# A change to a kernel

A Trainium2 kernel in raw Bass. Each change is traced through the code before it is run; then its result is given, and at the end why.

## The inputs

From the reference program:

~~~python
kernel_name = 'mk_perceiver_d2_seqx_r8_442a14'
~~~

The reference program's inputs, by name, type and shape:

~~~text
x: float32 [64, 32, 512]
ctx_4096: float32 [64, 257, 512]
L0_xattn_Wq: float32 [1536, 512]
L0_xattn_Wk: float32 [384, 512]
L0_xattn_Wv: float32 [384, 512]
L0_xattn_Wo: float32 [512, 1536]
L0_attn_wq: float32 [512, 512]
L0_attn_wk: float32 [512, 128]
L0_attn_wv: float32 [512, 128]
L0_attn_wo: float32 [512, 512]
L0_ffn_weight: float32 [512, 512]
L0_ffn_bias: float32 [512]
L0_ffn_lora_A: float32 [3, 16, 512]
L0_ffn_lora_B: float32 [3, 512, 16]
L0_ffn_lora_start_indices: int32 [4]
L1_xattn_conv_w: float32 [1, 2, 7]
L1_xattn_bn_gamma: float32 [1]
L1_xattn_bn_beta: float32 [1]
L1_attn_w_qkv: float32 [768, 512]
L1_attn_b_qkv: float32 [768]
L1_attn_w_o: float32 [512, 256]
L1_attn_b_o: float32 [512]
L1_ffn_W: float32 [512, 512]
L1_ffn_mask: bool [512, 512]
~~~

## The kernel

This version passes the check below. Parts that the changes do not touch are left out, as marked.

~~~python
from contextlib import ExitStack
import numpy as np
import concourse.bass as bass
from concourse import mybir
F32 = mybir.dt.float32
I32 = mybir.dt.int32
U8 = mybir.dt.uint8
ALU = mybir.AluOpType
ACT = mybir.ActivationFunctionType
AX = mybir.AxisListType
P = 128
B, L, D = 64, 32, 512
CTX = 257
DC = D // P
TB = P // L
NT = B // TB
EPS = 1e-5
KVH, G, HD = 4, 4, 96
KW = KVH * HD
# ... lines 20 to 26 stand in the diff
K_ROWS = [(0, 0, 96), (1, 64, 96), (1, 0, 64), (2, 0, 64), (3, 0, 96), (2, 64, 96)]
PARTS = [(0, 0, 0, 96, 0), (1, 0, 96, 128, 64), (1, 1, 0, 64, 0), (2, 1, 64, 128, 0), (3, 2, 0, 96, 0),
         (2, 2, 96, 128, 64)]
LANES = 4
AKVH, AG, AD = 8, 4, 16
# ... lines 32 to 37 left out
EH, EW = 8, 256
def wait(eng, sem, value):
    if not isinstance(value, int) or value > 0:
        eng.wait_ge(sem, value)
def build_program(nc, a):
    ctx = ExitStack()
    with ctx:
        def sb(name, shape, dt=F32):
            return ctx.enter_context(nc.sbuf_tensor(name, shape, dt))
        def sem(name):
            return ctx.enter_context(nc.semaphore(name))
        X = sb("X", [P, NT * D])
        mask = sb("mask", [P, DC, B * L], U8)
        ident = sb("ident", [P, P])
        neghalf = sb("neghalf", [P, 1])
        early = {k: sb(k, shape) for k, shape in (
            ("w_qkv", [P, DC, AQ + 2 * AKV]), ("w_o", [P, AG, D]), ("w_ffn", [P, DC, D]), ("loraA", [P, DC, NLR]),
            ("cos", [P, AD]), ("sin", [P, AD]),
            ("causal", [P, L]),
# ... lines 57 to 61 left out
        n1 = norm_sems(sem, "n1")
        qkv_filled = sem("l0_qkv_filled")
        ps = ctx.enter_context(nc.psum_tensor("psLane", [P, LANES, 1024], F32))
        def x_tile(t):
            return X[:, bass.ts(t, D)]
        phase_a(nc, a, X, mask, ident, neghalf, x_tile, ps, early, early_in, n1, qkv_filled)
        phase_rest(nc, a, X, mask, ident, neghalf, x_tile, ps, early, early_in, n1, qkv_filled)
def phase_a(nc, a, X, mask, ident, neghalf, x_tile, ps, early, early_in, n1, qkv_filled):
    ctx = ExitStack()
    with ctx:
        def sb(name, shape, dt=F32):
            return ctx.enter_context(nc.sbuf_tensor(name, shape, dt))
        def sem(name):
            return ctx.enter_context(nc.semaphore(name))
        WqT = sb("WqT", [P, DC, NKT * G * P])
        WkT = sb("WkT", [P, DC, KW])
        WvT = sb("WvT", [P, DC, KW])
        WoT = sb("WoT", [P, NKT * G, D])
        clast = sb("clast", [P, DC, B])
        hid = sb("hid", [P, TB, DC, S])
        xn = sb("xn", [P, D])
        xnT = sb("xnT", [P, DC, P])
        QT = sb("QT", [HD, KVH, TB, G * L])
# ... lines 85 to 93 stand in the diff
        top = [sb(f"top{k}", [P, DC, 8]) for k in range(3)]
        top_last = sb("top_last", [P, DC, 8])
        gate = sb("gate", [P, 1])
        rmax = sb("rmax", [P, KVH])
        nmax = sb("nmax", [P, KVH])
# ... lines 99 to 111 left out
        vlast_dram = nc.dram_tensor("vlast_dram", [B, KW], F32, kind="Internal").ap()
        banks = ps[:].rearrange("p u (b n) -> p (u b) n", b=2)
        psKV, psS, psPT, psO, psM = banks[:, 0:2], banks[:, 2:4], banks[:, 4:6], banks[:, 6], banks[:, 7]
        small0 = {"stats": stats[:].unsqueeze(1), "mv": mv[:].unsqueeze(1), "veps": veps[:].unsqueeze(1),
                  "rstd": rstd[:].unsqueeze(1)}
        xn0 = xn[:].unsqueeze(1)
# ... lines 118 to 128 left out
        zero_done = sem("zero_done")
        vlast_filled = sem("vlast_filled")
        vlast_evac = sem("vlast_evac")
        vlast_out = sem("vlast_out")
        vtail_in = sem("vtail_in")
        kv_filled = sem("kv_filled")
        kv_evac = sem("kv_evac")
        s_filled = sem("s_filled")
# ... lines 137 to 142 stand in the diff
        recip_done = sem("recip_done")
        o_evac = sem("o_evac")
        m_filled = sem("m_filled")
        m_evac = sem("m_evac")
        topk_step = sem("topk_step")
# ... lines 148 to 150 left out
        xn_ready = sem("xn_ready")
# ... lines 152 to 159 left out
        def m_ot(t, j):
            return 6 * t + 1 + j if j < TB - 1 else 6 * (t + 1) - 1 - (1 if isinstance(t, int) and t == NT - 1 else 0)
# ... lines 162 to 165 left out
        def over_tiles(eng, body):
            body(0, True, False)
            with eng.Fori(1, NT - 1) as t:
                body(t, False, False)
            body(NT - 1, False, True)
        block = ctx.enter_context(nc.Block())
        @block.sync
        def _(sp):
            sp.dma_start(ident[:], a["ident"]).then_inc(const_in, 16)
# ... lines 175 to 183 left out
                sp.dma_start(hid[:, j, :, 0:CTX], a["ctxT"][j]).then_inc(ctx_in[j], 16)
            sp.dma_start(shifted, a["shifted"]).then_inc(table_in, 16)
            sp.dma_start(taps[:], a["taps"].rearrange("(o n) -> o n", o=1).to_broadcast([P, 2 * TAPS])).then_inc(table_in, 16)
            sp.dma_start(batches[:], a["batches"]).then_inc(table_in, 16)
            sp.dma_start(chosen[:], a["chosen"]).then_inc(table_in, 16)
# ... lines 189 to 205 stand in the diff
                    for k, name in (("w_qkv", "w_qkv0"), ("w_o", "w_o0"), ("w_ffn", "w_ffn0"), ("loraA", "loraA"),
                                    ("cos", "cos"), ("sin", "sin"), ("causal", "causal"), ("block16", "block16"),
                                    ("jmask", "jmask")):
                        sp.dma_start(early[k][:], a[name]).then_inc(early_in, 16)
                    return
                for j in range(TB):
                    sp.wait_ge(kv_filled, kv(t, 5 * j + 4) + 1)
                    sp.wait_ge(topk_step, 8 * (TB * t + j) + 2)
                    sp.dma_start(hid[:, j, :, 0:CTX], a["ctxT"][TB * (t + 1) + j]).then_inc(ctx_in[j], 16)
                load_tail(t + 1)
            over_tiles(sp, body)
        @block.gpsimd
        def _(pool):
# ... lines 219 to 233 stand in the diff
        def _(pe):
            def next_bank(t, n):
                wait(pe, kv_evac, kv(t, n) - 1)
                return psKV[:, kv_bank(t, n), :]
            def xt(t):
                pe.wait_ge(xn_ready, t + 1)
                wait(pe, m_evac, m_xt(t))
                for c in range(DC):
                    mm = pe.transpose(psM[:, P * c:P * c + P], xn[:, P * c:P * c + P], ident[:])
                mm.then_inc(m_filled, 1)
            def v_latents(t):
                out = next_bank(t - 1, 20)
                pe.wait_ge(m_evac, m_xt(t) + 1)
                for c in range(DC):
                    mm = pe.matmul(out[:, 0:KW], xnT[:, c, :], WvT[:, c, :], start=(c == 0), stop=(c == DC - 1))
# ... lines 249 to 257 left out
            def k_part(t, j, k):
# ... lines 259 to 262 left out
                for c in range(DC):
                    mm = pe.matmul(out[:, 0:S], WkT[:, c, P * k:P * k + P], hid[:, j, c, :],
                                   start=(c == 0), stop=(c == DC - 1))
                mm.then_inc(kv_filled, 1)
            def v_part(t, j, s):
                out = next_bank(t, 5 * j + 3 + s)
                for c in range(DC):
                    mm = pe.matmul(out[:, 0:KW], hid[:, j, c, P * s:P * s + P], WvT[:, c, :],
                                   start=(c == 0), stop=(c == DC - 1))
                mm.then_inc(kv_filled, 1)
            def scores(t, j, h):
                b = TB * t + j
                wait(pe, exp_done, 4 * b + 2 * h)
                if h == 0:
                    pe.wait_ge(kv_evac, kv(t, 5 * j + 2) + 1)
                for g in (2 * h, 2 * h + 1):
                    mm = pe.matmul(psS[:, g % 2, 0:S], QT[:, g, j, :], KT[:, j % 2, g, :], start=True, stop=True)
                mm.then_inc(s_filled, 1)
            def turn_probs(t, j, g):
# ... lines 282 to 303 stand in the diff
            def next_qkv():
                pe.wait_ge(kv_evac, kv(NT - 1, 19) + 1)
                pe.wait_ge(n1["xnT"], 1)
                pe.wait_ge(early_in, 16 * EARLY_LOADS)
                self_qkv(pe, psKV[:, 0], psKV[:, 1], xnT, early["w_qkv"]).then_inc(qkv_filled, 1)
            def turn_out(t, j):
                if isinstance(t, int) and (t, j) == (NT - 1, TB - 1):
                    pe.wait_ge(n1["xnT"], 1)
                pe.wait_ge(m_evac, m_ot(t, j))
                pe.wait_ge(o_evac, TB * t + j + 1)
                for k in range(NKT):
                    mm = pe.transpose(psM[:, P * k:P * k + P], O[:, P * k:P * k + P], ident[:])
# ... lines 316 to 324 left out
            for c in range(DC):
                mm = pe.matmul(psS[0:B, 0, 0:KW], clast[:, c, :], WvT[:, c, :], start=(c == 0), stop=(c == DC - 1))
# ... lines 327 to 331 left out
            def body(t, first, last):
                k_part(t, 0, 0)
                k_part(t, 0, 1)
                if not first:
# ... lines 336 to 339 left out
                if first:
# ... lines 341 to 346 left out
                for j in range(TB):
# ... lines 348 to 358 left out
                    if j == TB - 1:
                        next_turn() if last else xt(t + 1)
# ... lines 361 to 374 left out
                    else:
                        if not last:
                            v_latents(t + 1)
                        values(t, j, 1)
                        if not last:
# ... lines 380 to 382 left out
                        if last:
# ... lines 384 to 389 left out
                if first:
                    pe.wait_ge(wo_in, 16)
            over_tiles(pe, body)
            turn_out(NT - 1, TB - 1)
            project(NT - 1)
        @block.scalar
        def _(act):
            def evac_k(t, j, k):
                act.wait_ge(kv_filled, kv(t, 5 * j + k) + 1)
                if k == 0:
                    wait(act, s_filled, 2 * (TB * t + j) - 2)
                for g, tile, lo, hi, at in PARTS:
                    if tile == k:
                        ins = act.activation(KT[at:at + hi - lo, j % 2, g, :], psKV[lo:hi, kv_bank(t, 5 * j + k), 0:S],
                                             ACT.Copy)
                ins.then_inc(kv_evac, 1)
            def evac_v(t, j, s):
                act.wait_ge(kv_filled, kv(t, 5 * j + 3 + s) + 1)
                if s == 0:
# ... lines 409 to 415 stand in the diff
                wait(act, s_filled, 2 * TB * t)
                act.wait_ge(kv_filled, kv(t - 1, 21 + k) + 1)
                src = psKV[:, kv_bank(t - 1, 21 + k), :].rearrange("p (r j q) -> p r j q", r=G, j=TB)
                for g, tile, lo, hi, at in PARTS:
                    if tile == k:
                        ins = act.activation(QT[at:at + hi - lo, g].rearrange("p j (r q) -> p r j q", r=G), src[lo:hi],
                                             ACT.Copy)
                ins.then_inc(kv_evac, 1)
            def exps(t, j, h):
                b = TB * t + j
                act.wait_ge(nmax_ready, 2 * b + h + 1)
                wait(act, pt_filled, 4 * b + 2 * h - 2)
                if h == 0:
                    wait(act, recip_done, b - 1)
                for g in (2 * h, 2 * h + 1):
                    act.activation(probs[:, g, :], psS[:, g % 2, 0:S], ACT.Exp, bias=nmax[:, g:g + 1],
                                   scale=XSCALE, accum_out=rsum[:, j % 2, g:g + 1]).then_inc(exp_done, 1)
            def evac_probs(t, j, g):
# ... lines 434 to 443 stand in the diff
            def body(t, first, last):
                for k in range(NKT):
                    evac_k(t, 0, k)
                evac_v(t, 0, 0)
                evac_v(t, 0, 1)
                if first:
                    for k in range(NKT):
                        evac_q(0, k)
                for j in range(TB):
                    exps(t, j, 0)
                    if j < TB - 1:
                        evac_k(t, j + 1, 0)
                        evac_k(t, j + 1, 1)
                    else:
                        evac_v(t, j, 1)
                    evac_probs(t, j, 0)
                    evac_probs(t, j, 1)
                    if last and j == TB - 1:
                        act.wait_ge(n1["xt"], 1)
                        act.activation(xnT[:].rearrange("p c q -> p (c q)"), psM, ACT.Copy).then_inc(n1["xnT"], 1)
                    exps(t, j, 1)
                    if j < TB - 2:
                        evac_k(t, j + 1, 2)
                        evac_v(t, j + 1, 0)
                        evac_probs(t, j, 2)
                        evac_probs(t, j, 3)
                        evac_v(t, j + 1, 1)
                    elif j == TB - 2:
                        evac_k(t, j + 1, 2)
                        evac_probs(t, j, 2)
                        evac_probs(t, j, 3)
                        evac_v(t, j + 1, 0)
                    else:
                        if not last:
                            evac_v_latents(t + 1)
                            evac_q(t + 1, 0)
                        evac_probs(t, j, 2)
                        evac_probs(t, j, 3)
                        if not last:
                            evac_q(t + 1, 1)
                            evac_q(t + 1, 2)
            over_tiles(act, body)
        @block.vector
        def _(dve):
            def norm_stats(t):
                wait(dve, xn_ready, t)
                dve.bn_stats(stats[:], x_tile(t)).then_inc(stats_done, 1)
                dve.wait_ge(stats_done, 2 * t + 1)
                wait(dve, rstd_ready, t)
# ... lines 493 to 496 left out
            def norm(t):
                dve.wait_ge(rstd_ready, t + 1)
                wait(dve, m_filled, m_xt(t - 1) + 1 if not (isinstance(t, int) and t == 0) else 0)
                dve.tensor_scalar(xn[:], x_tile(t), mv[:, 0:1], rstd[:, 0:1], ALU.subtract, ALU.mult)\
                   .then_inc(xn_ready, 1)
            def next_stats():
                def before():
                    dve.wait_ge(xn_ready, NT)
                    dve.wait_ge(topk_step, 8 * (TB * (NT - 1) + 1) + 2)
                tile_stats(dve, n1, 0, 0, x_tile(0), small0, gate, before)
            def next_rows():
                dve.wait_ge(m_filled, m_xt(NT - 1) + 1)
                norm_rows(dve, n1, 0, 0, x_tile(0), small0, xn0)
            def evac_xt(t):
                wait(dve, kv_filled, kv(t - 1, 20))
                dve.wait_ge(m_filled, m_xt(t) + 1)
                dve.tensor_copy(xnT[:].rearrange("p c q -> p (c q)"), psM)
                dve.tensor_copy(hid[:, :, :, CTX:S], psM.rearrange("p (c j q) -> p j c q", c=DC, j=TB))\
                   .then_inc(m_evac, 1)
            def row_max(t, j, h):
                b = TB * t + j
                dve.wait_ge(s_filled, 2 * b + h + 1)
                wait(dve, nmax_ready, 2 * b + h)
                dve.tensor_reduce(rmax[:, 2 * h:2 * h + 2], psS[:, :, 0:S], AX.X, ALU.max).then_inc(rmax_done, 1)
                dve.wait_ge(rmax_done, 2 * b + h + 1)
                wait(dve, exp_done, 4 * b + 2 * h - 2)
                dve.tensor_scalar(nmax[:, 2 * h:2 * h + 2], rmax[:, 2 * h:2 * h + 2], -XSCALE, None, ALU.mult)\
                   .then_inc(nmax_ready, 1)
            def evac_out(t, j):
                b = TB * t + j
                dve.wait_ge(exp_done, 4 * b + 4)
                wait(dve, o_evac, b)
                dve.reciprocal(rinv[:], rsum[:, j % 2, :]).then_inc(recip_done, 1)
                dve.wait_ge(recip_done, b + 1)
                dve.wait_ge(av_done, 4 * b + 4)
                wait(dve, m_filled, m_ot(t, j) if j else m_ot(t, 0) - 1)
                dve.tensor_tensor(O[:].rearrange("p (g d) -> p g d", g=KVH),
                                  psO[:, 0:KW].rearrange("p (g d) -> p g d", g=KVH),
                                  rinv[:].unsqueeze(2).to_broadcast([P, KVH, HD]), ALU.mult).then_inc(o_evac, 1)
            def evac_ot(t, j):
                dve.wait_ge(m_filled, m_ot(t, j) + 1)
                dve.tensor_copy(OT[:, :, :, j, :], psM[:, 0:KW].rearrange("p (k r q) -> p k r q", k=NKT, r=G))\
# ... lines 539 to 542 left out
            def topk(t, j, step):
                b = TB * t + j
                if step in (1, 2, 3, 4, 5, 7):
                    wait(dve, topk_step, 8 * b + step - 1)
# ... lines 547 to 550 left out
                if step in (1, 3, 5):
                    for c in range(DC):
                        ins = dve.max(top[step // 2][:, c, :], src[:, c, :] if step == 1 else work[:, c, :])
                elif step in (2, 4, 7):
                    picked = {2: top[0], 4: top[1], 7: top_last}[step]
                    for c in range(DC):
                        ins = dve.match_replace(work[:, c, :], picked[:, c, :],
                                                src[:, c, :] if step == 2 else work[:, c, :], GONE)
                elif step == 6:
                    dve.wait_ge(topk_step, 8 * b + 5)
                    ins = dve.tensor_copy(top_last[:, :, 0:4], top[2][:, :, 0:4])
                else:
                    dve.wait_ge(topk_step, 8 * b + 7)
                    ins = dve.tensor_scalar(mask[:, :, bass.ts(b, L)], work[:, :, 0:L], GONE, None, ALU.is_le)
                ins.then_inc(topk_step, 1)
# ... lines 566 to 576 left out
            def build_bands():
                band = early["band"]
                for tap in range(TAPS):
                    for ch in range(2):
                        w = taps[:, TAPS * ch + tap:TAPS * ch + tap + 1]
                        src = shifted[:, tap:tap + 3 * P]
                        if tap == 0:
                            ins = dve.tensor_scalar(band[:, ch], src, w, None, ALU.mult)
                        else:
                            dve.wait_ge(band_step, 2 * (tap - 1) + ch + 1)
                            ins = dve.scalar_tensor_tensor(out=band[:, ch], in0=src, scalar=w, in1=band[:, ch],
                                                           op0=ALU.mult, op1=ALU.add)
                        ins.then_inc(band_step, 1)
                dve.wait_ge(band_step, 2 * TAPS)
            dve.wait_ge(x0_in, 16)
            norm_stats(0)
            norm(0)
            evac_xt(0)
# ... lines 595 to 601 stand in the diff
                if not first:
                    evac_out(t - 1, TB - 1)
                    evac_ot(t - 1, TB - 1)
                    add_projected(t - 1)
                for j in range(TB):
                    if j:
                        evac_out(t, j - 1)
                    row_max(t, j, 0)
                    topk(t, j, 1)
                    if j:
                        evac_ot(t, j - 1)
                    if j == TB - 1 and not last:
                        evac_xt(t + 1)
                    topk(t, j, 2)
                    if j == 1:
                        next_stats() if last else norm_stats(t + 1)
                    if j == 2:
                        next_rows() if last else norm(t + 1)
                    row_max(t, j, 1)
                    if j == TB - 1 and last:
                        topk(t, j, 3)
                        evac_out(t, j)
                        topk(t, j, 4)
                        evac_ot(t, j)
                    for step in range(5 if j == TB - 1 and last else 3, 9):
                        topk(t, j, step)
            over_tiles(dve, body)
            add_projected(NT - 1)
def phase_rest(nc, a, X, mask, ident, neghalf, x_tile, ps, early, early_in, n1, qkv_filled):
    ctx = ExitStack()
    with ctx:
        def sb(name, shape, dt=F32):
            return ctx.enter_context(nc.sbuf_tensor(name, shape, dt))
        posT = sb("posT", [P, DC, NT * P])
        Y = sb("Y", [P, DC, 2, 2, B])
# ... lines 637 to 645 left out
        late = {k: sb(f"{k}1", shape, dt) for k, shape, dt in (
            ("w_o", [P, EW // P, D], F32), ("w_ffn", [P, DC, D], F32),
            ("ffn_mask", [P, DC, D], U8), ("b_qk", [P, 4], F32), ("b_v", [P, EW], F32), ("b_o", [P, D], F32),
            ("keep", [P, 2, L], F32))}
        late["w_qkv"] = early["w_qkv"]
        late_in = ctx.enter_context(nc.semaphore("late_in"))
        layer0(nc, a, X, mask, ident, neghalf, x_tile, ps, bufs, early, n1, qkv_filled, affine, late, late_in)
        mix_gates(nc, neghalf, ps, Y, ones, blend, early["band"], affine, late, late_in)
        layer1(nc, a, X, mask, ident, neghalf, x_tile, ps, bufs, blend, late)
# ... lines 655 to 665 left out
def norm_rstd(pool, n, t, u, small, neghalf):
    pool.wait_ge(n["veps"], t + 1)
    pool.tensor_tensor(small["rstd"][:, u], small["veps"][:, u], neghalf[:], ALU.pow).then_inc(n["rstd"], 1)
def norm_rows(dve, n, t, u, x, small, xn):
    dve.wait_ge(n["rstd"], t + 1)
    dve.tensor_scalar(xn[:, u], x, small["mv"][:, u, 0:1], small["rstd"][:, u, 0:1],
                      ALU.subtract, ALU.mult).then_inc(n["xn"], 1)
# ... lines 673 to 676 left out
        mm = pe.matmul(high[:, 0:2 * AKV], xnT[:, c], w_qkv[:, c, AQ:], start=(c == 0), stop=(c == DC - 1))
    return mm
def norm_turn(pe, n, t, u, xn, out, ident):
    pe.wait_ge(n["xn"], t + 1)
    for c in range(DC):
        mm = pe.transpose(out[:, P * c:P * c + P], xn[:, u, P * c:P * c + P], ident[:])
# ... lines 683 to 703 left out
def over_lanes(eng, slots, starts, stages):
# ... lines 705 to 708 left out
    first = sorted((opening[t] + x, t, n) for n, x in enumerate(slot) for t in range(2 * LANES) if t + x < 2 * LANES)
    last = sorted((closing[t + LANES - NT] + x, t, n) for n, x in enumerate(slot) for t in range(NT - LANES, NT)
# ... lines 711 to 718 left out
def layer0(nc, a, X, mask, ident, neghalf, x_tile, ps, bufs, early, n1, qkv_filled, affine, late, late_in):
    posT, Y, lanes, xn, xnT, small, jmask, ones = bufs
    ctx = ExitStack()
    with ctx:
        def sb(name, shape, dt=F32):
            return ctx.enter_context(nc.sbuf_tensor(name, shape, dt))
        def sem(name):
            return ctx.enter_context(nc.semaphore(name))
# ... lines 727 to 730 left out
        QT = sb("lane_QT", [P, LANES, TB, P])
# ... lines 732 to 734 left out
        zero_done = sem("l0_zero_done")
# ... lines 736 to 750 left out
        probs = lambda u: lanes[:, u, 1]
# ... lines 752 to 760 left out
        def _(sp):
            row = lambda x, n: x.rearrange("(o n) -> o n", o=1).to_broadcast([P, n])
            sp.dma_start(loraB[BIAS_ROW:BIAS_ROW + 1, :], a["ffn_bias"].rearrange("(o n) -> o n", o=1)).then_inc(w_in, 16)
            sp.wait_ge(zero_done, 3)
# ... lines 765 to 771 left out
            sp.wait_ge(s["qkv_filled"], NT)
            sp.dma_start(late["w_qkv"][:], a["w_qkv1"]).then_inc(late_in, 16)
        @block.gpsimd
        def _(pool):
            def clear_v(part, us):
                pool.memset(Vd[:, us], 0.0).then_inc(zero_done, 1)
                pool.wait_ge(zero_done, 1 + part)
                for j in range(TB):
                    wait(pool, ones_done, TB * part + j)
                    pool.memset(Vd[L * j:L * j + L, us, :, j, AD:AD + 1], 1.0).then_inc(ones_done, 1)
                pool.wait_ge(ones_done, TB * (part + 1))
            def clear_rest():
                clear_v(1, slice(1, LANES))
                pool.memset(loraB[0:BIAS_ROW, :], 0.0).then_inc(zero_done, 1)
                pool.wait_ge(zero_done, 3)
                pool.memset(lora_t[0:BIAS_ROW], 0.0).then_inc(zero_done, 1)
                pool.wait_ge(zero_done, 4)
                pool.memset(lora_t[BIAS_ROW:BIAS_ROW + 1], 1.0).then_inc(zero_done, 1)
                pool.wait_ge(zero_done, 5)
# ... lines 791 to 816 left out
        def _(pe):
            def first_turn(t, u):
                wait(pe, n3["xnT"], t - LANES + 1)
                norm_turn(pe, n1, t, u, xn, high(u), ident)
            def qkv(t, u):
                pe.wait_ge(n1["xnT"], t + 1)
                wait(pe, s["ffn_added"], t - LANES + 1)
# ... lines 824 to 830 left out
            def scores(t, u):
                pe.wait_ge(s["qt_ready"], t + 1)
                pe.wait_ge(s["kd_ready"], t + 1)
                for j in range(TB):
                    for a in range(2):
                        lo, at = 64 * a, 512 * a + P * j
# ... lines 837 to 839 left out
            def turn_probs(t, u):
# ... lines 841 to 843 left out
                mm.then_inc(s["pt_filled"], 1)
            def values(t, u):
                pe.wait_ge(s["pt_ready"], t + 1)
                w = TB * (AD + 1)
                for g in range(AKVH):
                    at = 512 * (g // 4) + w * (g % 4)
# ... lines 850 to 869 left out
            def lora_up(t, u):
                if isinstance(t, int) and t == 0:
                    pe.wait_ge(w_in, 32)
                    pe.wait_ge(zero_done, 5)
# ... lines 874 to 881 left out
        def _(act):
            def evac_xnT(n):
                def stage(t, u):
                    act.wait_ge(n["xt"], t + 1)
                    act.activation(xnT[:, u].rearrange("p c q -> p (c q)"), high(u), ACT.Copy).then_inc(n["xnT"], 1)
                return stage
            def spread_v(t, u):
# ... lines 889 to 891 left out
                for j in range(TB):
                    rows = slice(L * j, L * j + L)
                    ins = act.activation(Vd[rows, u, :, j, 0:AD],
                                         high(u)[rows, AKV:2 * AKV].rearrange("p (g d) -> p g d", g=AKVH), ACT.Copy)
                ins.then_inc(s["v_spread"], 1)
            def evac_q(t, u):
                act.wait_ge(s["qk_turned"], t + 1)
                act.activation(QT[:, u].rearrange("p j (r q) -> p r j q", r=AG),
                               low(u).rearrange("p (r j q) -> p r j q", r=AG, j=TB), ACT.Copy).then_inc(s["qt_ready"], 1)
            def exps(t, u):
                act.wait_ge(s["s_shifted"], t + 1)
                for a in range(2):
                    ins = act.activation(probs(u)[:, 512 * a:512 * a + 512].rearrange("p (g j k) -> p j g k", g=4, j=TB),
                                         sm(u)[:, 512 * a:512 * a + 512].rearrange("p (j g k) -> p j g k", j=TB, g=4),
                                         ACT.Exp, scale=ASCALE)
                ins.then_inc(s["p_ready"], 1)
            def evac_pt(t, u):
                act.wait_ge(s["p_ready"], t + 1)
                act.wait_ge(s["pt_filled"], t + 1)
                act.activation(pT(u), ps[:, u, :], ACT.Copy).then_inc(s["pt_ready"], 1)
            def evac_ot(t, u):
                act.wait_ge(s["ot_filled"], t + 1)
                act.activation(OT(u).rearrange("p r (j q) -> p j r q", j=TB),
                               high(u).rearrange("p (j r q) -> p j r q", j=TB, r=AG), ACT.Copy).then_inc(s["ot_ready"], 1)
# ... lines 916 to 922 left out
        def _(dve):
# ... lines 924 to 929 left out
            def rope(t, u):
                dve.wait_ge(s["qkv_filled"], t + 1)
                wait(dve, s["crucial_reduced"], t - LANES + 1)
                wait(dve, s["rest_reduced"], t - LANES + 1)
# ... lines 934 to 938 left out
                for h in range(2):
                    ins = dve.tensor_tensor(dst[:, :, half * h:half * h + half], src[:, :, half * (1 - h):half * (2 - h)],
                                            sin[:, half * h:half * h + half].unsqueeze(1).to_broadcast([P, QKH, half]),
                                            ALU.mult)
                ins.then_inc(s["rope_terms"], 1)
# ... lines 944 to 949 left out
            def mask_scores(t, u):
                dve.wait_ge(s["s_filled"], t + 1)
                v = sm(u).rearrange("p (n k) -> p n k", k=L)
                dve.tensor_tensor(v, ps[:, u, :].rearrange("p (n k) -> p n k", k=L),
                                  causal[:].unsqueeze(1).to_broadcast([P, 32, L]), ALU.add).then_inc(s["s_masked"], 1)
                dve.wait_ge(s["s_masked"], t + 1)
                dve.tensor_reduce(small["rmax"][:, u], v, AX.X, ALU.max).then_inc(s["max_done"], 1)
            def normalise(t, u):
# ... lines 958 to 964 left out
                for h in range(2):
                    ins = dve.tensor_tensor(dst[:, h], src[:, h, :, :, 0:AD],
                                            rinv[:, h].unsqueeze(3).to_broadcast([P, 4, TB, AD]), ALU.mult)
                ins.then_inc(s["o_ready"], 1)
# ... lines 969 to 971 left out
            def lora_mask(t, u):
                dve.wait_ge(s["lora_filled"], t + 1)
                if isinstance(t, int) and t == 0:
                    dve.wait_ge(zero_done, 5)
                wait(dve, s["ffn_filled"], t - LANES + 1)
# ... lines 977 to 983 left out
            def crucial_features(t, u):
                dve.wait_ge(n3["xnT"], t + 1)
                dve.tensor_tensor(crucial(u).rearrange("p (c n) -> p c n", c=DC), posT[:, :, bass.ts(t, P)],
                                  mask[:, :, bass.ts(t, P)], ALU.mult).then_inc(s["crucial_ready"], 1)
            def reduce_part(which, part, ready, done):
                def stage(t, u):
                    dve.wait_ge(s[ready], t + 1)
                    src = part(u).rearrange("p (c j n) -> p c j n", c=DC, j=TB)
                    for kind, op in ((0, ALU.max), (1, ALU.add)):
                        ins = dve.tensor_reduce(Y[:, :, kind, which, bass.ts(t, TB)], src, AX.X, op)
                    ins.then_inc(s[done], 1)
                return stage
            def before1(t):
                wait(dve, n3["xt"], t - LANES + 1)
# ... lines 998 to 1008 left out
def mix_gates(nc, neghalf, ps, Y, ones, blend, band, affine, late, late_in):
    ctx = ExitStack()
    with ctx:
        def sb(name, shape, dt=F32):
            return ctx.enter_context(nc.sbuf_tensor(name, shape, dt))
        def sem(name):
            return ctx.enter_context(nc.semaphore(name))
# ... lines 1016 to 1030 left out
        def _(pe):
            pe.wait_ge(mean_step, 2)
            for o in range(DC):
                pairs = [(i, ch) for i in (o - 1, o, o + 1) if 0 <= i < DC for ch in range(2)]
                for n, (i, ch) in enumerate(pairs):
                    at = P * (o - i + 1)
# ... lines 1037 to 1044 left out
        def _(pool):
            pool.wait_ge(step, 7)
            for w in range(2):
                ins = pool.tensor_tensor(rstd[:, w:w + 1], moment[:, w:w + 1], neghalf[:], ALU.pow)
            ins.then_inc(pow_done, 1)
# ... lines 1050 to 1055 left out
        def _(dve):
# ... lines 1057 to 1068 left out
            dve.tensor_scalar(moment[:], sums, 1.0 / count, None, ALU.mult).then_inc(step, 1)
# ... lines 1070 to 1074 left out
            dve.tensor_tensor(sq[:], Z[:], Z[:], ALU.mult).then_inc(step, 1)
# ... lines 1076 to 1078 left out
            dve.tensor_scalar(moment[:], sums2, 1.0 / count, EPS, ALU.mult, ALU.add).then_inc(step, 1)
# ... lines 1080 to 1083 left out
            dve.tensor_scalar(z, z, affine[:, 0:1], affine[:, 1:2], ALU.mult, ALU.add).then_inc(step, 1)
# ... lines 1085 to 1089 left out
def layer1(nc, a, X, mask, ident, neghalf, x_tile, ps, bufs, blend, late):
    posT, Y, lanes, xn, xnT, small, jmask, ones = bufs
    ctx = ExitStack()
    with ctx:
        def sb(name, shape, dt=F32):
            return ctx.enter_context(nc.sbuf_tensor(name, shape, dt))
        def sem(name):
            return ctx.enter_context(nc.semaphore(name))
        w_qkv, w_o, w_ffn, b_qk, b_v, b_o, keep = (
            late[k] for k in ("w_qkv", "w_o", "w_ffn", "b_qk", "b_v", "b_o", "keep"))
        QK = sb("lane_QK", [P, LANES, 4, P])
        V = sb("lane_V", [P, LANES, EW])
# ... lines 1102 to 1119 left out
        def _(sp):
            def store(t, u):
# ... lines 1122 to 1124 left out
                else:
                    sp.dma_start(a["y"][bass.ds(t, 1)].rearrange("a p d -> (a p) d"), x_tile(t)).then_inc(out_done, 16)
            over_lanes(sp, SLOTS1, STARTS1, {"store": store})
            sp.wait_ge(out_done, 16 * NT)
        @block.gpsimd
        def _(pool):
# ... lines 1131 to 1133 left out
            def spread_k(t, u):
                pool.wait_ge(s["qk_ready"], t + 1)
                for half in range(2):
                    ins = pool.tensor_tensor(Kd(u)[:, half], QK[:, u, 2 + half].rearrange("p (j k) -> p j k", j=TB)
                                             .unsqueeze(2).to_broadcast([P, TB, 4, L]),
                                             jmask[:].unsqueeze(1).unsqueeze(3).to_broadcast([P, TB, 4, L]), ALU.mult)
                ins.then_inc(s["kd_ready"], 1)
# ... lines 1141 to 1150 left out
        def _(pe):
            def turn_mix(t, u):
                pe.wait_ge(s["mixed"], t + 1)
                wait(pe, s["ffn_added"], t - LANES + 1)
# ... lines 1155 to 1174 left out
            def turn_probs(t, u):
# ... lines 1176 to 1179 left out
                mm.then_inc(s["pt_filled"], 1)
            def values(t, u):
                pe.wait_ge(s["pt_ready"], t + 1)
                for h in range(EH):
                    n, at = h // 4, L * (h % 4)
# ... lines 1185 to 1202 left out
        def _(act):
            def evac_xnT(n):
                def stage(t, u):
                    act.wait_ge(n["xt"], t + 1)
                    wait(act, s["ffn_filled"], t - LANES + 1)
                    act.activation(xnT[:, u].rearrange("p c q -> p (c q)"), high(u), ACT.Copy).then_inc(n["xnT"], 1)
                return stage
            def evac_qk(t, u):
                act.wait_ge(s["qkv_filled"], t + 1)
                wait(act, s["kd_ready"], t - LANES + 1)
                for n in range(4):
                    ins = act.activation(QK[:, u, n], low(u)[:, P * n:P * n + P], ACT.Identity, bias=b_qk[:, n:n + 1])
                ins.then_inc(s["qk_ready"], 1)
# ... lines 1216 to 1218 left out
            def evac_pt(t, u):
                act.wait_ge(s["pt_filled"], t + 1)
                wait(act, s["av_filled"], t - LANES + 1)
                act.activation(pT(u), ps[:, u, :], ACT.Copy).then_inc(s["pt_ready"], 1)
            def evac_ot(t, u):
                act.wait_ge(s["av_filled"], t + 1)
                act.activation(OT(u).rearrange("p n q -> p (n q)"), high(u)[:, 0:EW], ACT.Copy).then_inc(s["ot_ready"], 1)
# ... lines 1226 to 1228 left out
        def _(dve):
            def gate_crucial(t, u):
                wait(dve, s["pt_filled"], t - LANES + 1)
                v = mixed(u).rearrange("p (c j n) -> p c j n", c=DC, j=TB)
                m = mask[:, :, bass.ts(t, P)].rearrange("p c (j n) -> p c j n", j=TB)
                dve.tensor_tensor(v, m, blend[:, :, 1, bass.ts(t, TB)].unsqueeze(3).to_broadcast([P, DC, TB, L]),
                                  ALU.mult).then_inc(s["gated"], 1)
# ... lines 1236 to 1240 left out
            def mix(t, u):
                dve.wait_ge(s["gate_added"], t + 1)
                v = mixed(u).rearrange("p (c n) -> p c n", c=DC)
                dve.tensor_tensor(v, v, posT[:, :, bass.ts(t, P)], ALU.mult).then_inc(s["mixed"], 1)
# ... lines 1245 to 1247 left out
            def before4(t):
                dve.wait_ge(s["mix_added"], t + 1)
                wait(dve, n5["xt"], t - LANES + 1)
# ... lines 1251 to 1258 left out
            def evac_v(t, u):
                dve.wait_ge(s["qkv_filled"], t + 1)
                wait(dve, s["av_filled"], t - LANES + 1)
                dve.tensor_tensor(V[:, u], high(u)[:, 0:EW], b_v[:], ALU.add).then_inc(s["v_ready"], 1)
            def mask_scores(t, u):
                dve.wait_ge(s["s_filled"], t + 1)
                v = p[:, u].rearrange("p (h k) -> p h k", h=EH)
                dve.tensor_tensor(v, low(u)[:, 0:EW].rearrange("p (h k) -> p h k", h=EH),
                                  keep[:, 0].unsqueeze(1).to_broadcast([P, EH, L]), ALU.mult).then_inc(s["s_kept"], 1)
                dve.wait_ge(s["s_kept"], t + 1)
                dve.tensor_tensor(v, v, keep[:, 1].unsqueeze(1).to_broadcast([P, EH, L]), ALU.add).then_inc(s["s_masked"], 1)
                dve.wait_ge(s["s_masked"], t + 1)
                dve.tensor_reduce(small["rmax"][:, u, 0:EH], v, AX.X, ALU.max).then_inc(s["max_done"], 1)
            def spread_p(t, u):
# ... lines 1273 to 1281 left out
                for j in range(TB):
                    ins = dve.tensor_scalar(Pd(u)[:, :, j], v, jmask[:, j:j + 1], None, ALU.mult)
                ins.then_inc(s["pd_ready"], 1)
# ... lines 1285 to 1368 left out
~~~

## The check

Each version is built for the chip and then run in the instruction-level simulator with its race detector on. The run must end, and the outputs must be finite and agree with the reference within bounds. A version can fail by a data race, a semaphore race, a deadlock, NaN or inf, wrong values, a read of memory that it has not written, or a refusal by the build. The simulator fills memory that was never written with NaN and refuses most reads of bytes that still belong to an earlier tile.

## Change 1, to the kernel above

~~~diff
--- before.py
+++ after.py
@@ -20,7 +20,8 @@
 NKT = KW // P
 S = CTX + L
 TAIL = L + 1
-TAIL_ROWS = 65
+PAIR = 2 * TAIL
+TAIL_LOADS = 2 + 2 * TB
 XSCALE = 1.0 / float(np.sqrt(np.float32(HD)))
 TOPK = 20
 GONE = -3.0e38
@@ -85,9 +86,11 @@
         KT = sb("KT", [HD, 2, KVH, S])
         V = sb("V", [P, 2, 2, KW])
         Vlat = sb("Vlat", [P, KW])
-        Vtail = sb("Vtail", [TAIL_ROWS, TB, KW])
+        Vtail = sb("Vtail", [PAIR, TB, 2, 2 * HD])
         probs = sb("probs", [P, KVH, S])
-        probsT = sb("probsT", [P, 2, 3, P])
+        probsT = sb("probsT", [P, 2, 2, P])
+        probsTail = sb("probsTail", [PAIR, 2, P])
+        tails = sb("tails", [P, 2, 2, TAIL])
         O = sb("O", [P, KW])
         OT = sb("OT", [P, NKT, G, TB, L])
         work = sb("work", [P, DC, CTX])
@@ -137,6 +140,7 @@
         rmax_done = sem("rmax_done")
         nmax_ready = sem("nmax_ready")
         exp_done = sem("exp_done")
+        tails_ready = sem("tails_ready")
         pt_filled = sem("pt_filled")
         pt_evac = sem("pt_evac")
         av_done = sem("av_done")
@@ -189,17 +193,22 @@
             sp.dma_start(starts_i[:], a["starts"].rearrange("(o n) -> o n", o=1).to_broadcast([NLR, 4])).then_inc(table_in, 16)
             sp.dma_start(x_v[:, 1:NT], a["x"][:, 1:NT]).then_inc(x_in, 16)
             sp.dma_start(WoT[:], a["WoT"]).then_inc(wo_in, 16)
-            sp.wait_ge(zero_done, 4)
+            sp.wait_ge(zero_done, 3)
             sp.wait_ge(vlast_evac, 1)
             sp.dma_start(vlast_dram, O[0:B, :]).then_inc(vlast_out, 16)
             sp.wait_ge(vlast_out, 16)
             def load_tail(t):
                 wait(sp, av_done, 16 * t)
-                sp.dma_start(Vtail[0:1, :, :].rearrange("a j n -> a (j n)"),
-                             vlast_dram[bass.ts(t, TB), :].rearrange("(a j) n -> a (j n)", a=1)).then_inc(vtail_in, 16)
+                vlast = vlast_dram[bass.ts(t, TB), :].rearrange("(a j) (h n) -> a j h n", a=1, h=2)
+                for odd in range(2):
+                    at, cols = TAIL * odd, slice(HD * odd, HD * odd + HD)
+                    sp.dma_start(Vtail[at:at + 1, :, :, cols], vlast[:, :, :, cols]).then_inc(vtail_in, 16)
                 wait(sp, kv_evac, kv(t - 1, 20) + 1)
                 for j in range(TB):
-                    sp.dma_start(Vtail[1:TAIL, j, :], Vlat[L * j:L * j + L, :]).then_inc(vtail_in, 16)
+                    vlat = Vlat[L * j:L * j + L, :].rearrange("p (h n) -> p h n", h=2)
+                    for odd in range(2):
+                        at, cols = TAIL * odd + 1, slice(HD * odd, HD * odd + HD)
+                        sp.dma_start(Vtail[at:at + L, j, :, cols], vlat[:, :, cols]).then_inc(vtail_in, 16)
             load_tail(0)
             def body(t, first, last):
                 if last:
@@ -219,15 +228,24 @@
             pool.memset(neghalf[:], -0.5).then_inc(zero_done, 1)
             pool.memset(top_last[:], GONE).then_inc(zero_done, 1)
             pool.memset(Vtail[:], 0.0).then_inc(zero_done, 1)
-            pool.memset(probsT[:, :, 2, :], 0.0).then_inc(zero_done, 1)
-            pool.wait_ge(zero_done, 4)
+            pool.wait_ge(zero_done, 3)
             def rstd_of(t):
                 wait(pool, xn_ready, t)
                 pool.wait_ge(veps_ready, t + 1)
                 pool.tensor_tensor(rstd[:], veps[:], neghalf[:], ALU.pow).then_inc(rstd_ready, 1)
+            def gather_tails(t, j, h):
+                b = TB * t + j
+                pool.wait_ge(exp_done, 4 * b + 2 * h + 2)
+                wait(pool, pt_filled, 4 * b + 2 * h - 2)
+                pool.tensor_copy(tails[:, h], probs[:, 2 * h:2 * h + 2, 2 * P:S]).then_inc(tails_ready, 1)
+            def body(t, first, last):
+                for j in range(TB):
+                    for h in range(2):
+                        if j == 1 and h == 1 and not last:
+                            rstd_of(t + 1)
+                        gather_tails(t, j, h)
             rstd_of(0)
-            with pool.Fori(1, NT) as t:
-                rstd_of(t)
+            over_tiles(pool, body)
             pool.wait_ge(xn_ready, NT)
             norm_rstd(pool, n1, 0, 0, small0, neghalf)
         @block.tensor
@@ -282,22 +300,28 @@
                 at = 4 * (TB * t + j) + g
                 pe.wait_ge(exp_done, at + 1)
                 wait(pe, pt_evac, at - 1)
-                for k, (lo, hi) in enumerate(((0, P), (P, 2 * P), (2 * P, S))):
-                    mm = pe.transpose(psPT[0:hi - lo, g % 2, P * k:P * k + P], probs[:, g, lo:hi], ident[:])
+                for k in range(2):
+                    mm = pe.transpose(psPT[:, g % 2, P * k:P * k + P], probs[:, g, P * k:P * k + P], ident[:])
+                if g % 2:
+                    pe.wait_ge(tails_ready, 2 * (TB * t + j) + g // 2 + 1)
+                    mm = pe.transpose(psPT[0:PAIR, 1, 2 * P:3 * P], tails[:, g // 2].rearrange("p g n -> p (g n)"), ident[:])
                 mm.then_inc(pt_filled, 1)
             def values(t, j, g):
                 b = TB * t + j
                 pe.wait_ge(pt_evac, 4 * b + g + 1)
                 if g == 0:
                     pe.wait_ge(kv_evac, kv(t, 5 * j + 4) + 1)
-                    pe.wait_ge(vtail_in, 80 * (t + 1))
+                    pe.wait_ge(vtail_in, 16 * TAIL_LOADS * (t + 1))
                     wait(pe, o_evac, b)
                 out = psO[:, HD * g:HD * g + HD]
                 cols = slice(HD * g, HD * g + HD)
-                pe.matmul(out, probsT[:, g % 2, 0, :], V[:, j % 2, 0, cols], start=True, stop=False)
-                pe.matmul(out, probsT[:, g % 2, 1, :], V[:, j % 2, 1, cols], start=False, stop=False)
-                pe.matmul(out, probsT[0:TAIL_ROWS, g % 2, 2, :], Vtail[:, j, cols],
-                          start=False, stop=True).then_inc(av_done, 1)
+                pe.matmul(out, probsT[:, g % 2, 0, :], V[:, j % 2, 0, cols], start=(g % 2 == 0), stop=False)
+                mm = pe.matmul(out, probsT[:, g % 2, 1, :], V[:, j % 2, 1, cols], start=False, stop=False)
+                if g % 2:
+                    h = g // 2
+                    mm = pe.matmul(psO[:, 2 * HD * h:2 * HD * h + 2 * HD], probsTail[:, h, :], Vtail[:, j, h, :],
+                                   start=False, stop=True)
+                mm.then_inc(av_done, 1)
             def next_turn():
                 pe.wait_ge(m_evac, m_ot(NT - 1, TB - 2) + 1)
                 norm_turn(pe, n1, 0, 0, xn0, psM, ident)
@@ -409,7 +433,7 @@
                     wait(act, av_done, 4 * (TB * t + j) - 4)
                 act.activation(V[:, j % 2, s, :], psKV[:, kv_bank(t, 5 * j + 3 + s), 0:KW], ACT.Copy).then_inc(kv_evac, 1)
             def evac_v_latents(t):
-                wait(act, vtail_in, 80 * t)
+                wait(act, vtail_in, 16 * TAIL_LOADS * t)
                 act.wait_ge(kv_filled, kv(t - 1, 20) + 1)
                 act.activation(Vlat[:], psKV[:, kv_bank(t - 1, 20), 0:KW], ACT.Copy).then_inc(kv_evac, 1)
             def evac_q(t, k):
@@ -434,10 +458,10 @@
                 at = 4 * (TB * t + j) + g
                 act.wait_ge(pt_filled, at + 1)
                 wait(act, av_done, at - 1)
-                act.activation(probsT[:, g % 2, 0:2, :].rearrange("p a q -> p (a q)"), psPT[:, g % 2, 0:2 * P], ACT.Copy)
-                act.activation(probsT[0:TAIL, g % 2, 2, :], psPT[0:TAIL, g % 2, 2 * P:3 * P],
-                               ACT.Copy).then_inc(pt_evac, 1)
-            act.wait_ge(zero_done, 4)
+                ins = act.activation(probsT[:, g % 2].rearrange("p a q -> p (a q)"), psPT[:, g % 2, 0:2 * P], ACT.Copy)
+                if g % 2:
+                    ins = act.activation(probsTail[:, g // 2, :], psPT[0:PAIR, 1, 2 * P:3 * P], ACT.Copy)
+                ins.then_inc(pt_evac, 1)
             act.wait_ge(vlast_filled, 1)
             act.activation(O[0:B, :], psS[0:B, 0, 0:KW], ACT.Copy).then_inc(vlast_evac, 1)
             evac_v_latents(0)
@@ -595,7 +619,7 @@
             dve.wait_ge(table_in, 80)
             choose_adapters()
             build_bands()
-            dve.wait_ge(zero_done, 4)
+            dve.wait_ge(zero_done, 3)
             dve.wait_ge(x_in, 16)
             dve.wait_ge(vlast_out, 16)
             def body(t, first, last):
~~~

### Trace

1. Hunks in order.
   - Constants: TAIL_ROWS=65 goes; PAIR=66, TAIL_LOADS=10 (TAIL=33, TB=4).
   - Buffers: Vtail becomes [66,4,2,192]; probsT loses its third block; probsTail [66,2,128] and tails [128,2,2,33] are new.
   - Semaphore tails_ready is new.
   - sync: zero_done target 3; load_tail issues 10 DMAs on vtail_in.
   - gpsimd: the probsT memset goes; gather_tails and a body over tiles come in; the rstd_of calls move into that body.
   - tensor: the tail transpose is done once per head pair into psPT slot 1; values uses one start per pair and one tail matmul over 192 columns of psO.
   - scalar: vtail_in target 160t; evac_probs writes probsTail on odd g; the zero_done wait goes.
   - vector: zero_done target 3.

2. Space. Vtail stays at 1536 floats per partition. probsT shrinks by 1024 bytes, probsTail adds 1024, and tails adds 528. The growth is small and the full total is not printed.

3. Zeroing. Do exactly three increments reach zero_done? They are the memsets of neghalf, top_last and Vtail, then `pool.wait_ge(zero_done, 3)`. sync waits for 3 before writing Vtail, and vector waits for 3 before top-k. The removed scalar wait guarded the zeroed third block of probsT, which no longer exists; its remaining parts are fully written by an activation before PE reads them. Other waits on zero_done in omitted lines of phase_a cannot be judged.

4. Tail loads. Each call issues 2 + 4·2 = 10 DMAs, 160 counts. values at t=0 waits 160, at t=7 waits 1280, at t=15 waits 2560, always the full total. The next call starts with `wait(sp, av_done, 16 * t)`, so no later increment can fill an earlier target. evac_v_latents(t) waits 160t before overwriting Vlat. Rows 0..32 get the even head in columns 0:96 and rows 33..65 the odd head in 96:192; the other quarters stay zero from the memset. The shapes agree: [1,4,2,96] on both sides, then [32,2,96] on both sides.

5. tails. gather_tails copies probs[:,2h:2h+2,256:289], two runs of 33, SBUF to SBUF, which gpsimd may do. Could it overwrite tails that PE still reads? At b=1, h=0 it waits pt_filled 2, which is after turn_probs(0,0,1), the reader of tails[:,0]. Could exps overwrite probs before the copy? exps waits pt_filled 4b+2h-2, reached only by an odd g, and that turn first waited `tails_ready, 2 * (TB * t + j) + g // 2 + 1`. The chain holds.

6. PSUM bits in psO. At g=0, start=True clears the bank's written bits and writes columns 0:96. At g=1 the first matmul finds clear bits at 96:192 and overwrites, and the second adds. The tail matmul adds onto 0:192, all with set bits. g=2 clears the bits again, but the data in 0:192 stay. The Trainium skill's PSUM page states that first_mm clears bits, not data, across the whole 2 KiB bank, and allows this with disjoint columns. psO holds 384 floats in its own bank 6. Zero rows of Vtail multiply finite probabilities.

7. psPT and probsTail. The tail transpose gives [66,128] in slot 1, columns 256:384; `wait(pe, pt_evac, at - 1)` covers the previous odd use. probsTail[:,h] was last read at av_done at-3, and scalar waits for at-1. Both are ordered.

8. gpsimd order in a middle tile. For t=7 the queue is gather(7,0,0), gather(7,0,1), gather(7,1,0), rstd_of(8), gather(7,1,1), and so on. Does rstd_of(8) block anything it needs? veps comes from norm_stats(8), which vector runs at j=1 before row_max(7,1,1). exps(7,1,1), and so gather(7,1,1), comes only after that row_max. The placement before gather(7,1,1) therefore matches vector's order, and norm(8) at j=2 gets rstd_ready. Tiles 0..14 produce rstd_of(1) to rstd_of(15), the same set as the removed loop.

9. gpsimd order in the last tile. The old queue finished rstd_of(15) and then ran `pool.wait_ge(xn_ready, NT)` and `norm_rstd(...)`. Now eight gathers for t=15 stand ahead of those. Who needs n1["rstd"], and when? On vector, body(15) at j=1 runs next_stats, and at j=2 runs `next_rows() if last else norm(t + 1)`. next_rows calls norm_rows(dve, n1, 0, ...), whose first line is `dve.wait_ge(n["rstd"], t + 1)`, hence n1["rstd"] >= 1. The printed producer is norm_rstd on gpsimd, which writes small["rstd"] and increments n["rstd"].

10. Does gpsimd reach norm_rstd before vector needs it? With t=15, j=2, b=62, gather_tails(15,2,1) waits exp_done 4·62+2+2 = 252. Scalar raises exp_done to 252 only in exps(15,2,1), which begins with `act.wait_ge(nmax_ready, 2 * b + h + 1)` = 126. Counts 125 and 126 of nmax_ready come from row_max(15,2,0) and row_max(15,2,1). In the vector body row_max(t,j,1) stands after the `if j == 2` line with next_rows. So vector in next_rows waits for gpsimd's norm_rstd, gpsimd in gather_tails(15,2,1) waits for scalar's exponentials, and scalar waits for vector's row_max(15,2,1). The cycle closes.

11. Could another route raise n1["rstd"]? rstd_of increments rstd_ready, a different semaphore. `if j == 1 and h == 1 and not last` adds nothing in the last tile, and norm_rstd is called only after over_tiles(pool, body). tile_stats is not printed, but it precedes norm_rstd, which itself waits n["veps"]; the old queue had norm_rstd free to run at that point. Nothing printed breaks the cycle.

12. Weighing. Layout, counts, written bits and buffer reuse trace clean. The cycle in the last tile depends on program order alone, so it occurs on every schedule, before any output is stored. The forecast is a hang with vector in next_rows, gpsimd in gather_tails(15,2,1) and scalar in exps(15,2,1).

Verdict before the run: it deadlocks (chance of passing: 3 in 100).

### Result

The version deadlocked.

~~~text
DeadlockException: Deadlock detected!
simulate(): machine quiescent with 6 timeline(s) still parked — deadlock:
  Core 0: DVE waits for PL, PL waits for ACT, ACT waits for DVE.
  The program has branches, so an instruction said to be still to come may never run.
  Core 0: DVE is stuck at I-3289 (TensorScalarPtr, kernel.py:695): n1_rstd (Sem104) is 0 and must be >= 1. PL I-360 (TensorTensor, kernel.py:692) would add 1, but comes 7 instructions after I-350, where PL is stuck; 11 more instructions would add to it.
  Core 0: PL is stuck at I-350 (EventSemaphore, just before kernel.py:240): exp_done (Sem133) is 250 and must be >= 252. ACT I-2314 (Activation, kernel.py:455) would add 1, but comes 1 instruction after I-2313, where ACT is stuck; 5 more instructions would add to it.
  Core 0: ACT is stuck at I-2313 (EventSemaphore, just before kernel.py:455): nmax_ready (Sem132) is 125 and must be >= 126. DVE I-3295 (TensorScalarPtr, kernel.py:547) would add 1, but comes 4 instructions after I-3289, where DVE is stuck; 2 more instructions would add to it.
  Core 0: PE is stuck at I-1583 (EventSemaphore, just before kernel.py:304): exp_done (Sem133) is 250 and must be >= 251. ACT I-2314 (Activation, kernel.py:455) would add 1, but comes 1 instruction after I-2313, where ACT is stuck; 5 more instructions would add to it.
  ... the rest is left out
~~~

## Trying a fix

Step 10 found this cycle: DVE I-3289 is next_rows with n1_rstd at 0, PL I-350 is gather_tails(15,2,1) needing exp_done 252, and ACT I-2313 is exps(15,2,1) needing nmax_ready 126. The repair is to put norm_rstd ahead of that gather, where rstd_of stands in other tiles.

~~~diff
--- before.py
+++ after.py
@@ -242,11 +242,13 @@
                 for j in range(TB):
                     for h in range(2):
-                        if j == 1 and h == 1 and not last:
-                            rstd_of(t + 1)
+                        if j == 1 and h == 1:
+                            if last:
+                                pool.wait_ge(xn_ready, NT)
+                                norm_rstd(pool, n1, 0, 0, small0, neghalf)
+                            else:
+                                rstd_of(t + 1)
                         gather_tails(t, j, h)
             rstd_of(0)
             over_tiles(pool, body)
-            pool.wait_ge(xn_ready, NT)
-            norm_rstd(pool, n1, 0, 0, small0, neghalf)
         @block.tensor
         def _(pe):
~~~

next_stats precedes row_max(15,1,1) on vector, so norm_rstd before gather_tails(15,1,1) follows vector's order. The earlier gather(15,1,0) needs only exp_done 246, from exps after row_max(15,1,0). The xn_ready wait still guards rstd, and no count or buffer size changes. The likely remaining risk is a wrong value or a late race that the hang concealed; the PSUM and tail traces make that small. Chance of passing: 91 in 100.

The patched version passed the check.

The pass confirms that the placement breaks the cycle, and it showed no second fault; the patched version was not run on a chip. The patch cures the fault and keeps the whole change, but gather_tails(15, 1, 1) and later gathers now wait behind `norm_rstd`. By the code, directly before `gather_tails(15, 2, 1)` would serve too (not run). The try also rests on `tile_stats`, whose body is left out, to raise the `veps` count that `norm_rstd` awaits; the pass agrees with that. The forecast's "needs only exp_done 246" is false: that gather also waits for `pt_filled` 242.

## Why change 1 failed

The deciding rule is program order within each queue, from the code: an instruction that another queue needs must not stand behind a wait which that queue, itself or through a third, satisfies only after it has passed its own wait for the instruction. Before the change the printed gpsimd queue held, after its memsets and their `zero_done` wait, only the `rstd_of` calls and the `xn_ready` wait ahead of `norm_rstd`. The Trainium skill's PSUM page calls the vector, scalar and gpsimd queues strict FIFO, so a chip would hang too (not run).

The trace in hindsight. The forecast of a deadlock was right, and steps 9 and 10 decided it. Step 1 says that the `rstd_of` calls move into the body, but `rstd_of(0)` stays ahead of it. Step 11 could not read `tile_stats`, which is left out; the message settles that doubt, since vector is already past it in `next_rows` and `n1_rstd` is still 0. The patched version leaves the pair-wise tail layout, the single start per pair in psO and the 160-count loads of steps 4 to 7 as the change made them, so its pass agrees with those steps, though no run tested each alone. Step 2 left the space total unformed, and the run shows that the build accepted it.

To carry over. When work that waits on other engines is put on an in-order queue ahead of an existing instruction, find who waits for that instruction in the first and last trips too, and check that the new waits do not depend, directly or through other queues, on what that waiter does only after its own wait.
